# A change to a kernel

A Trainium2 kernel in raw Bass. Each change is traced through the code before it is run; then its result is given, and at the end why.

## The inputs

The reference program's inputs, by name, type and shape:

~~~text
x: float32 [8, 128, 256]
ctx_2048: float32 [8, 128, 256]
mask_Bx1x2048_fk1: float32 [8, 1, 256]
mask_BxS2_bk0: bool [8, 128]
L0_attn_Wq: float32 [256, 256]
L0_attn_bq: float32 [256]
L0_attn_Wk: float32 [256, 256]
L0_attn_bk: float32 [256]
L0_attn_Wv: float32 [256, 256]
L0_attn_bv: float32 [256]
L0_attn_Wo: float32 [256, 256]
L0_attn_bo: float32 [256]
L0_xattn_Wq: float32 [128, 128]
L0_xattn_bq: float32 [128]
L0_xattn_Wk: float32 [128, 128]
L0_xattn_bk: float32 [128]
L0_xattn_Wv: float32 [128, 128]
L0_xattn_bv: float32 [128]
L0_ffn_w_gate: float32 [1024, 256]
L0_ffn_w_up: float32 [1024, 256]
L0_ffn_w_down: float32 [256, 1024]
L1_attn_Wq: float32 [256, 256]
L1_attn_Wk: float32 [256, 256]
L1_attn_Wv: float32 [256, 256]
L1_attn_Wo: float32 [256, 256]
L1_attn_bo: float32 [256]
L1_xattn_wq: float32 [256, 256]
L1_xattn_bq: float32 [256]
L1_xattn_wkv: float32 [512, 256]
L1_xattn_bkv: float32 [512]
L1_xattn_wp: float32 [256, 256]
L1_xattn_bp: float32 [256]
L1_ffn_w_gate: float32 [1024, 256]
L1_ffn_w_up: float32 [1024, 256]
L1_ffn_w_down: float32 [256, 1024]
L2_attn_Wq: float32 [256, 256]
L2_attn_Wk: float32 [256, 256]
L2_attn_Wv: float32 [256, 256]
L2_attn_Wo: float32 [256, 256]
L2_ffn_Wg: float32 [8, 256]
L2_ffn_W1: float32 [896, 256]
L2_ffn_W2: float32 [256, 896]
L2_ffn_W3: float32 [896, 256]
L2_ffn_A1: float32 [8, 32, 256]
L2_ffn_B1: float32 [8, 896, 32]
L2_ffn_A2: float32 [8, 32, 896]
L2_ffn_B2: float32 [8, 256, 32]
L2_ffn_A3: float32 [8, 32, 256]
L2_ffn_B3: float32 [8, 896, 32]
L3_attn_Wq: float32 [256, 256]
L3_attn_Wkv: float32 [256, 128]
L3_attn_Wo: float32 [256, 256]
L3_attn_bo: float32 [256]
L3_xattn_ssm_kernel: float32 [16, 256]
L3_xattn_D: float32 [16]
L3_ffn_w1: float32 [682, 256]
L3_ffn_w3: float32 [682, 256]
L3_ffn_w2: float32 [256, 682]
~~~

## The kernel

This version passes the check below. Parts that the changes do not touch are left out, as marked.

~~~python
from contextlib import ExitStack
import concourse.bass as bass
from concourse import mybir
F32 = mybir.dt.float32
BF = mybir.dt.bfloat16
FR = mybir.dt.float32r
I32 = mybir.dt.int32
U32 = mybir.dt.uint32
U8 = mybir.dt.uint8
ALU = mybir.AluOpType
ACT = mybir.ActivationFunctionType
AX = mybir.AxisListType.X
B, S, D, H = 8, 128, 256, 16
MAGIC = 12582912.0
EXPONENT = 0x7F800000
Q_PARTS = (0, 1, 2, 0, 1, 0)
K_PARTS = (0, 0, 0, 1, 1, 2)
NSTAGE = 12
class Lane:
    def __init__(self, sem):
        self.sem, self.n, self.ops = sem, 0, []
    def __call__(self, f, *after, tick=True):
        if tick:
            self.n += 1
        self.ops.append((f, after, tick))
        return (self.sem, self.n) if tick else None
    def play(self, eng):
        seen = {}
        def wait(after):
            for t in after:
                if t is None:
                    continue
                if isinstance(t, list):
                    wait(t)
                elif seen.get(id(t[0]), 0) < t[1]:
                    seen[id(t[0])] = t[1]
                    eng.wait_ge(t[0], t[1])
        for f, after, tick in self.ops:
# ... lines 39 to 43 left out
    def __init__(self, bufs):
        self.bufs, self.free, self.at = bufs, [[] for _ in bufs], -1
    def take(self):
        self.at = (self.at + 1) % len(self.bufs)
        free, self.free[self.at] = self.free[self.at], None
        assert free is not None
        return self.at, self.bufs[self.at], free
    def done(self, i, *tokens):
        self.free[i] = list(tokens)
def build(nc, IN, OUT, stop=NSTAGE):
    ctx = ExitStack()
    with ctx:
        def sb(name, shape, dt=F32):
            return ctx.enter_context(nc.sbuf_tensor(name, shape, dt))
        def sem(name):
            return ctx.enter_context(nc.semaphore(name))
        V, A, PL, PE = (Lane(sem(n)) for n in ("s_vec", "s_act", "s_pool", "s_pe"))
        SP = Lane(None)
        loads = {}
        def dma(name, out, in_, *after):
            if name not in loads:
                loads[name] = [sem("d_" + name), 0]
            s = loads[name]
            s[1] += 16
            SP(lambda e: e.dma_start(out, in_).then_inc(s[0], 16), *after, tick=False)
            return (s[0], s[1])
        def mm(out, lhsT, rhs, start, stop, *after, tick=False):
            return PE(lambda e: e.matmul(out, lhsT, rhs, start=start, stop=stop, skip_group_check=True),
                      *after, tick=tick)
        def tr(out, in_, ident, *after, tick=False):
            return PE(lambda e: e.transpose(out, in_, ident), *after, tick=tick)
        psum = [ctx.enter_context(nc.psum_tensor(f"bank{i}", [128, 512], F32)) for i in range(8)]
# ... lines 76 to 118 left out
        def shared(suffix, kinds):
            with ExitStack() as c:
                return [c.enter_context(nc.sbuf_tensor(n + suffix, shape, dt)) for n, (shape, dt) in
                        zip(("oT", "QS", "KS", "wB"), kinds)]
        oT, QS, KS, wB = shared("", (([128, 2, B * S], F32), ([128, H, B * S], BF), ([128, H, B * S], BF),
                                     ([128, 8192], F32)))
        oTr, QSr, KSr, wBr = shared("r", (([128, 2, B * S], FR), ([128, 8192], FR), ([128, 8192], FR),
                                          ([128, 8192], FR)))
        G = KS[:, :, :].rearrange("p h t -> p (h t)").bitcast(F32)
        G2 = QS[:, :, :].rearrange("p h t -> p (h t)").bitcast(F32)
        ctok = oT[:, :, :].rearrange("p c t -> p (c t)").rearrange("p (b d) -> p b d", b=B)
        scr = {n: nc.dram_tensor(n, (3, 128 * 2048), BF, kind="Internal").ap() for n in ("scrq", "scrk")}
        scrm = nc.dram_tensor("scrm", (1, 2048), BF, kind="Internal").ap()
        scr["scrk4"] = nc.dram_tensor("scrk4", (3, 64 * 1024), BF, kind="Internal").ap()
# ... lines 133 to 138 left out
        def load(name, region, off, src, shape, *after):
            buf = {"A": wA, "B": wB}.get(region, region) if isinstance(region, str) else region
            n = 1
            for k in shape:
                n *= k
            dst = buf[:, off:off + n]
            if len(shape) == 2:
                dst = dst.rearrange("p (a b) -> p a b", a=shape[0])
                src = src.rearrange("(a p) b -> p a b", p=128)
            return dst, dma(name, dst, src, *after)
        W, later = {}, []
        def load_next():
            if later:
                key, f = later.pop(0)
                W[key] = f()
        t_mh = V(lambda e: e.memset(mhalf[:, :], -0.5))
        hfree = [[] for _ in range(4)]
        def layernorm(bs):
            return ln_scale(bs, ln_stats(bs))
        def ln_stats(bs):
            g0, g1 = bs[0], bs[-1] + 1
            for b in bs:
                t = V(lambda e, b=b: e.bn_stats(stats[:, b, :], x[:, b, :]), xt[b])
                t = V(lambda e, b=b: e.bn_aggr(mv[:, b, :], stats[:, b, :]), t)
            t = V(lambda e: e.tensor_scalar(ve[:, g0:g1], mv[:, g0:g1, 1], 1e-5, None, ALU.add), t)
            return PL(lambda e: e.tensor_tensor(rstd[:, g0:g1], ve[:, g0:g1], mhalf[:, g0:g1], ALU.pow), t, t_mh)
        def ln_scale(bs, t):
            th = {}
            for b in bs:
                th[b] = V(lambda e, b=b: e.tensor_scalar(
                    hr[:, b % 4, :], x[:, b, :], mv[:, b, 0:1], rstd[:, b:b + 1], ALU.subtract, ALU.mult),
                    t, hfree[b % 4])
            return th
        def to_features(src, th, dst, pairs, *after, ring=banks, off=0):
            out = {}
            for p in pairs:
                i, bk, fr = ring.take()
                for k, b in enumerate((2 * p, 2 * p + 1)):
                    for c in range(2):
                        tp = tr(bk[:, k * 256 + c * 128:k * 256 + c * 128 + 128],
                                src[:, b % 4, c * 128:c * 128 + 128], ident[:, :], fr, th[b], t_c0,
                                tick=(k + c == 2))
                    hfree[b % 4] = [tp]
                hfree[(2 * p) % 4] = [tp]
                t = A(lambda e, bk=bk, p=p: e.copy(
                    dst[:, :, p * 256 - off:p * 256 + 256 - off].rearrange("q c (b t) -> q b c t", b=2),
                    bk[:, :].rearrange("q (b c t) -> q b c t", b=2, c=2)), tp, *after)
                ring.done(i, t)
                out[2 * p] = out[2 * p + 1] = t
            return out
        lnt = {}
        def features(hf, dst, ring=banks, ahead=True):
            if hf == 0:
                lnt.clear()
                lnt.update(layernorm(range(0, 4)))
            elif not ahead:
                lnt.update(layernorm(range(4, 8)))
            tT = to_features(hr, lnt, dst, (2 * hf, 2 * hf + 1), ring=ring)
            if hf == 0 and ahead:
                lnt.update(layernorm(range(4, 8)))
            return tT
        ready, begun = {}, set()
        def pair_features(p):
            begun.add(p)
            t = ln_stats(range(2 * p, 2 * p + 2))
            yield
            th = ln_scale(range(2 * p, 2 * p + 2), t)
            yield
            ready.update(to_features(hr, th, hT, (p,)))
        def half_features(hf):
            todo = [[p for p in (2 * n, 2 * n + 1) if p not in begun] for n in range(2)]
            if hf == 0 and todo[0]:
                lnt.update(layernorm(range(2 * todo[0][0], 2 * todo[0][-1] + 2)))
            if todo[hf]:
                ready.update(to_features(hr, lnt, hT, todo[hf]))
            if hf == 0 and todo[1]:
                lnt.update(layernorm(range(2 * todo[1][0], 2 * todo[1][-1] + 2)))
            if hf == 1:
                begun.clear()
            return ready
        def add_bias(bc, th, t_b):
            for b in range(B):
                xt[b] = [PL(lambda e, b=b: e.tensor_tensor(x[:, b, :], x[:, b, :], bc[:, :], ALU.add), th[b], t_b)]
        def residual(p, i, bk, tp):
            t = V(lambda e: e.tensor_tensor(x[:, 2 * p:2 * p + 2, :], x[:, 2 * p:2 * p + 2, :],
                                            bk[:, :].rearrange("q (b d) -> q b d", b=2), ALU.add),
                  tp, xt[2 * p], xt[2 * p + 1])
            banks.done(i, t)
            xt[2 * p] = xt[2 * p + 1] = [t]
            return t
        def down(p, src, nk, w, t_src, t_w):
            i, bk, fr = banks.take()
            for k, b in enumerate((2 * p, 2 * p + 1)):
                for c in range(nk):
                    tp = mm(bk[:, k * 256:k * 256 + 256], src[:, c, b * S:b * S + S], w[:, c, :], c == 0,
                            c == nk - 1, fr, t_src, t_w, tick=(c == nk - 1 and k == 1))
            residual(p, i, bk, tp)
            return tp
# ... lines 237 to 266 left out
        def stack_read(*args):
            g = stack_steps(*args)
            while True:
                try:
                    next(g)
                except StopIteration as end:
                    return end.value
# ... lines 274 to 276 left out
        def advance():
            for g in list(active):
                try:
                    next(g)
                except StopIteration:
                    active.remove(g)
        def begin(head, steps, started=False):
            if not started:
                for _ in head(0):
                    pass
            active.append(head(1))
            for _ in range(steps):
                advance()
        def attention(bs, nt, kr, kc, mrow, kv, scale, t_stack, t_v, place, use, t_free, mask=None, maskT=None,
                      beside=None, ended=None):
            N = 128 * nt
# ... lines 293 to 297 left out
            def rows_unit(b, u):
# ... lines 299 to 310 left out
                for k in range(hpb):
                    h = g * hpb + k
                    tp = mm(bk[:, k * N:k * N + N], QS[0:kr, h, cq + tc * 128:cq + tc * 128 + 128],
                            KS[0:kr, kv(h), ck:ck + N], first, k == hpb - 1, fr, t_stack[b],
                            tick=(k == hpb - 1))
                    first = False
# ... lines 317 to 365 left out
            def cols_unit(b, u):
# ... lines 367 to 374 left out
                for k in range(hpb):
                    h = g * hpb + k
                    tp = mm(bk[:, k * N:k * N + N], KS[0:kc, kv(h), ck + s_ * 128:ck + s_ * 128 + 128],
                            QS[0:kc, h, cq:cq + N], first, k == hpb - 1, fr, t_stack[b], t_max[b],
                            tick=(k == hpb - 1))
                    first = False
# ... lines 381 to 390 left out
            def norm(b, jj, bi, ub, tpv):
                ui, ut, uf = Uring.take()
                t = A(lambda e: e.copy(ut[:, :], ub[:, :]), tpv, uf)
                ubanks.done(bi, t)
                yield
                i, bk, fr = banks.take()
                for q in range(4):
                    s_ = q * 128 if nt == 1 else (q % 2) * 256 + (q // 2) * 128
                    tp = tr(bk[:, q * 128:q * 128 + 128], ut[:, s_:s_ + 128], ident[:, :], fr, t, tick=(q == 3))
                Uring.done(ui, tp)
                yield from use(b, jj, i, bk, tp)
# ... lines 402 to 416 left out
        def heads16(b, i, bk, tp):
            s_ = b % 2
            v = bk[:, :].rearrange("p (h r) -> p h r", r=32)
            t = V(lambda e: e.reciprocal(rec[:, s_, :], v[:, :, 16]), tp, recfree[s_])
            t = V(lambda e: e.tensor_tensor(ot[:, s_, :].rearrange("p (h d) -> p h d", d=16), v[:, :, 0:16],
                                            rec[:, s_, :].unsqueeze(2).broadcast_to([128, 16, 16]), ALU.mult),
                  t, otfree[s_])
            recfree[s_] = t
            banks.done(i, t)
            return t
        def to_oT(b, t_o, *after):
            i, bk, fr = banks.take()
            for c in range(2):
                tp = tr(bk[:, c * 128:c * 128 + 128], ot[:, b % 2, c * 128:c * 128 + 128], ident[:, :], fr, t_o,
                        tick=(c == 1))
            otfree[b % 2] = [tp]
            t = A(lambda e: e.copy(oT[:, :, b * S:b * S + S], bk[:, 0:256].rearrange("p (c t) -> p c t", c=2)),
                  tp, *after)
            banks.done(i, t)
            return t
# ... lines 437 to 441 left out
            def _(e):
                SP.play(e)
                for s_, n in loads.values():
                    e.wait_ge(s_, n)
            @block.vector
            def _(e):
                V.play(e)
            @block.scalar
            def _(e):
                A.play(e)
            @block.gpsimd
            def _(e):
                PL.play(e)
            @block.tensor
            def _(e):
                PE.play(e)
# ... lines 458 to 481 left out
        K0 = scr["scrk"].rearrange("p (f t) -> f p t", t=2048)
        t_stack, t_v = {}, {}
        def l0x_kv(hf):
            t_k = []
            for p in (2 * hf, 2 * hf + 1):
                i, bk, fr = banks.take()
                tp = mm(bk[:, :], xwk, ctok[:, 2 * p:2 * p + 2, :], True, True, fr, t_xw, t_ctok, tick=True)
                t_k.append(split3(bk[:, :], bias[:, 7:8], K0[:, :, p * 512:p * 512 + 512], tp, i, t_bias)[0])
            for b in range(4 * hf, 4 * hf + 4):
                i, bk, fr = banks.take()
                for s_ in range(2):
                    tp = mm(bk[:, s_ * 128:s_ * 128 + 128], ctok[:, b, s_ * 128:s_ * 128 + 128], xwv, True, True, fr,
                            t_xw, t_ctok, tick=(s_ == 1))
                ri, rt, rf = Rring.take()
                t = V(lambda e, rt=rt, bk=bk: e.tensor_tensor(
                    rt[:, 0:256].rearrange("p (s o) -> p s o", s=2), bk[:, 0:256].rearrange("p (s o) -> p s o", s=2),
                    b2_bc[:, 0:128].unsqueeze(1).broadcast_to([128, 2, 128]), ALU.add), tp, rf, t_xw)
                banks.done(i, t)
                for s_ in range(2):
                    o = (b * 2 + s_) * 168
                    t2 = PL(lambda e, rt=rt, o=o, b=b, s_=s_: e.tensor_scalar(
                        vaug[:, o:o + 144].rearrange("p (h r) -> p h r", r=9)[:, :, 0:8],
                        rt[:, s_ * 128:s_ * 128 + 128].rearrange("p (h d) -> p h d", d=8),
                        smc[:, b * 2 + s_:b * 2 + s_ + 1], None, ALU.mult), t, t_va, t_sm0)
                Rring.done(ri, t2)
                t_v[b] = t2
            t_kk = stack_read(f"l0ks{hf}", KS, "scrk", K_PARTS, 8, H, hf * 1024, 1024, 2048, 64 * hf, t_k)
            return t_kk
        kvs = G2.rearrange("p (c t) -> p c t", t=B * S)
        th = {}
        t_ctxv = {}
        for hf in range(2):
            tT = features(hf, hT)
            th = lnt
            c0 = hf * 512
            for ec in range(2):
                zs = []
                for w in (wq, wk, wv):
                    i, bk, fr = banks.take()
                    for dc in range(2):
                        tp = mm(bk[:, :], w[:, dc, ec * 128:ec * 128 + 128], hT[:, dc, c0:c0 + 512], dc == 0, dc == 1,
                                fr, t_w0, tT[4 * hf], tT[4 * hf + 2], tick=(dc == 1))
                    zs.append((i, bk, tp))
                phi = []
                for n, (i, bk, tp) in enumerate(zs[:2]):
                    bcol = bias[:, 2 * n + ec:2 * n + ec + 1]
                    ri, rt, rf = Rring.take()
                    ei, eb, ef = Ering.take()
                    t0 = A(lambda e, eb=eb, bk=bk, bcol=bcol: e.activation(eb[:, :], bk[:, :], ACT.Exp, bias=bcol,
                                                                           scale=1.0), tp, ef, t_bias)
                    t1 = V(lambda e, rt=rt, bk=bk, bcol=bcol: e.tensor_scalar(rt[:, :], bk[:, :], bcol, 0.0, ALU.add,
                                                                              ALU.max), tp, t0, rf, t_bias)
                    banks.done(i, t0, t1)
                    t2 = V(lambda e, rt=rt, eb=eb: e.scalar_tensor_tensor(out=eb[:, :], in0=eb[:, :], scalar=1.0,
                                                                          in1=rt[:, :], op0=ALU.min, op1=ALU.add),
                           t0, t1)
                    Rring.done(ri, t2)
                    phi.append((ei, eb, t2))
                i, bk, tp = zs[2]
                ki, kb, kt = phi[1]
                bcol = bias[:, 4 + ec:5 + ec]
                t3 = V(lambda e, kb=kb, bk=bk, bcol=bcol: e.scalar_tensor_tensor(
                    out=kb[:, :], in0=bk[:, :], scalar=bcol, in1=kb[:, :], op0=ALU.add, op1=ALU.mult), tp, kt)
                banks.done(i, t3)
                ts = []
                for b in range(4 * hf, 4 * hf + 4):
                    ts.append(V(lambda e, b=b, kb=kb, ec=ec: e.tensor_tensor_scan(
                        kvs[:, ec, b * S:b * S + S], ones[:, :], kb[:, (b % 4) * S:(b % 4) * S + S], 0.0,
                        ALU.mult, ALU.add), t3, t_c0))
                Ering.done(ki, ts[-1])
                qi, qb, qt = phi[0]
                t4 = V(lambda e, qb=qb, ec=ec, c0=c0: e.scalar_tensor_tensor(
                    out=kvs[:, 2 + ec, c0:c0 + 512], in0=qb[:, :], scalar=0.25, in1=kvs[:, ec, c0:c0 + 512],
                    op0=ALU.mult, op1=ALU.mult), ts, qt)
                Ering.done(qi, t4)
                t_ctxv[hf] = t4
        add_bias(bo_bc, th, t_bo)
        t_kk = [l0x_kv(0), l0x_kv(1)]
        for p in range(4):
            t_l0 = down(p, kvs[:, 2:4, :], 2, wo, t_ctxv[p // 2], t_wo)
        if stop == 1:
            return finish()
        order = (0, 1, 4, 5, 2, 3, 6, 7)
        def qcol(b):
            return (2 * (b // 4) + b % 2) * 256
        t = V(lambda e: e.tensor_scalar(srow, wB[0:1, 6144:8192], 1.0, 4194304.0, ALU.subtract, ALU.mult), t_sm0, t_l0)
        t = dma("smrow", scrm[:, :], srow, t)
        dma("l0z", QS[49:116, :, 0:512], IN["c_zero"][:, :, 0:512].bitcast(BF).broadcast_to([67, H, 512]), t_l0)
        dma("l0z", QS[0:64, :, 512:1024], IN["c_zero"][:, :, 0:512].bitcast(BF).broadcast_to([64, H, 512]), t_l0)
        t_z = dma("l0z", QS[113:116, :, 512:1024], IN["c_zero"][:, :, 0:512].bitcast(BF).broadcast_to([3, H, 512]), t_l0)
        dma("l0e", KS[52:64, :, :], IN["c_zero"].bitcast(BF).broadcast_to([12, H, 1024]))
        for hf in range(2):
            r = 64 * hf + 48
            dma("l0e", KS[r:r + 1, :, :], scrm[0:1, hf * 1024:hf * 1024 + 1024].unsqueeze(1)
                .broadcast_to([1, H, 1024]), t)
            dma("l0e", QS[r:r + 1, :, hf * 512:hf * 512 + 512], IN["c_one3"][0:1, :, 0:512].bitcast(BF), t_l0)
            t_ext = dma("l0e", KS[r + 1:r + 4, :, :], IN["c_one3"].bitcast(BF))
        t_qs = {}
        def head_l0x(hf):
            th = layernorm(range(4 * hf, 4 * hf + 4))
            if hf == 1:
                yield
            for p in (2 * hf, 2 * hf + 1):
                i, bk, fr = banks.take()
                tp = mm(bk[:, :], xwq, hr[:, (2 * p) % 4:(2 * p) % 4 + 2, :], True, True, fr, t_xw, th[2 * p],
                        th[2 * p + 1], tick=True)
                hfree[(2 * p) % 4] = hfree[(2 * p + 1) % 4] = [tp]
                t_qs[2 * p] = t_qs[2 * p + 1] = split3(bk[:, :], bias[:, 6:7], Q0[:, :, p * 512:p * 512 + 512], tp, i,
                                                       t_bias, last=None if hf else V)[0]
                if p % 2 == 0:
                    for b in (2 * p, 2 * p + 1):
                        q_load(b, t_l0)
                yield
        def q_load(b, *after):
            r = 64 * (b // 4) + 49
            if b % 4 > 1:
                dma(f"l0q{b}", QS[r:r + 3, :, qcol(b):qcol(b) + 256], IN["c_zero"][:, :, 0:256].bitcast(BF).broadcast_to([3, H, 256]), *after)
            t = stack_read(f"l0q{b}", QS[:, :, qcol(b):], "scrq", Q_PARTS, 8, H, b * 256, 256, 2048, r - 49, t_qs[b],
                           *after)
            t_stack[b] = [t, t_kk[b // 4], t_ext, t_z]
        def q_next(b, tp):
            if b % 4 < 2:
                q_load(b + 2, tp)
        o8free = [[], []]
        l0x_bank = {}
        def use_l0x(b, jj, i, bk, tp):
            s_ = b % 2
            v = bk[:, :].rearrange("p (tc g r) -> p tc g r", tc=2, r=32)
            rv = rec[:, s_, :].rearrange("p (tc g) -> p tc g", tc=2)
            t = V(lambda e: e.reciprocal(rv, v[:, :, :, 8]), tp, recfree[s_])
            t = V(lambda e: e.tensor_tensor(rv, rv, smc[:, 2 * b:2 * b + 2].unsqueeze(2).broadcast_to([128, 2, 8]),
                                            ALU.mult), t)
            o = ot[:, s_, :].rearrange("p (tc j d) -> p tc j d", tc=2, d=8)[:, :, 8 * jj:8 * jj + 8, :]
            t = V(lambda e: e.tensor_tensor(o, v[:, :, :, 0:8], rv.unsqueeze(3).broadcast_to([128, 2, 8, 8]),
                                            ALU.mult), t, otfree[s_])
            recfree[s_] = t
            banks.done(i, t)
            if jj == 1:
                yield
                i2, bk2, fr2 = banks.take()
                for tc in range(2):
                    tp = tr(bk2[:, tc * 128:tc * 128 + 128], ot[:, s_, tc * 128:tc * 128 + 128], ident[:, :], fr2, t,
                            tick=(tc == 1))
                otfree[s_] = [tp]
                t = V(lambda e: e.tensor_tensor(x[:, b, :], x[:, b, :], bk2[:, 0:256], ALU.add), tp, xt[b])
                banks.done(i2, t)
                xt[b] = [t]
                if b % 2 == 1 and b // 2 in ():
                    active.append(pair_features(b // 2))
        begin(head_l0x, 1)
        attention(order, 2, 116, 116, 49, lambda h: h, 8 ** -0.5, t_stack, t_v,
                  lambda b: (64 * (b // 4), qcol(b), (b % 4) * 256), use_l0x, t_l0, ended=q_next)
        if stop == 2:
            return finish()
        def upper(out, in_, *after):
            return V(lambda e: e.tensor_copy(out, in_), *after)
        def lower(out, in_, up, *after):
            return V(lambda e: e.tensor_tensor(out, in_, up.bitcast(F32), ALU.subtract), *after)
        hlo = QSr[:, 6144:8192].rearrange("p (c t) -> p c t", c=2)
        def swiglu(ws, dn, nf, gbuf, t_free, prep=None, cols=None, beside=None):
            hhi = oTr
            tT = half_features(0)
            tg = {}
            def terms(a, b):
                return [(a[0], b[0])] + ([(a[0], b[1])] if b[1] is not None else []) + \
                    ([(a[1], b[0])] if a[1] is not None else [])
            def split_h(hf, tT):
                sl = slice(hf * 512, hf * 512 + 512)
                t = upper(hhi[:, :, sl], hT[:, :, sl], tT[4 * hf], tT[4 * hf + 2], t_free)
                return lower(hlo[:, :, sl], hT[:, :, sl], hhi[:, :, sl], t)
            def down2(p):
                hf = p // 2
                g, tgs = gbuf(hf), tg[hf]
                i, bk, fr = banks.take()
                for k, b in enumerate((2 * p, 2 * p + 1)):
                    n = 0
                    for c in range(nf):
                        todo = terms(g, dn)
                        for gp, dp in todo:
                            last = c == nf - 1 and (gp, dp) is todo[-1] or n == len(todo) * nf - 1
                            tp = mm(bk[:, k * 256:k * 256 + 256], gp[:, c, (b % 4) * S:(b % 4) * S + S], dp[:, c, :],
                                     n == 0, last, fr, tgs, dn[2], tick=(last and k == 1))
                            n += 1
                v = x[:, 2 * p:2 * p + 2, :]
                r = bk[:, :].rearrange("q (b d) -> q b d", b=2)
                if cols is None:
                    residual(p, i, bk, tp)
                else:
                    t = V(lambda e: e.scalar_tensor_tensor(out=v, in0=r, scalar=cols[2], in1=v, op0=ALU.mult,
                                                           op1=ALU.add), tp, xt[2 * p], xt[2 * p + 1], ws[0][2](0))
                    banks.done(i, t)
                    xt[2 * p] = xt[2 * p + 1] = [t]
                return tp
            if prep:
                prep(0)
                prep(1)
            t_d = None
            turn = 0 if gbuf(0) is gbuf(1) else 2
            for hf in range(2):
                if hf == 1:
                    tT = half_features(1)
                th = split_h(hf, tT)
                c0 = hf * 512
                ghi, glo = gbuf(hf)
                tg[hf] = []
                for f in range(nf):
                    if prep and hf == 0:
                        prep(f + 2)
                    bs_ = []
                    for w in ws:
                        i, bk, fr = banks.take()
                        n = 0
                        hp = (hhi, hlo)
                        for wi, hi_ in ((0, 0), (0, 1), (1, 0)):
                            if w[wi] is None:
                                continue
                            last = (wi == 1) or (w[1] is None and hi_ == 1)
                            for dc in range(2):
# ... lines 700 to 749 left out
        def l0_prep_all(n):
            if n < 8:
                l0_prep(n)
            if n == 7:
                t_dwp.extend([t_lo[8], t_lo[9]])
# ... lines 755 to 757 left out
        def project_split(hf, w, src, t_src, t_w, dst, bcols=None, sl=None, ring=banks):
# ... lines 759 to 786 left out
        def place16(b):
            return 0, b * S, b * S
        t_oT, after = {}, {}
        def use16(b, jj, i, bk, tp):
            t = heads16(b, i, bk, tp)
            yield
            t_oT[b] = to_oT(b, t)
            if b % 2 == 1:
                yield
                after["t"] = down(b // 2, oT, 2, after["w"], [t_oT[b - 1], t_oT[b]], after["t_w"])
                if b == 3 and after.get("next"):
                    active.append(after.pop("next")(0))
                if b // 2 in after.get("pairs", ()):
                    active.append(pair_features(b // 2))
# ... lines 801 to 806 left out
        def read_stacks():
            while reads:
                for _ in reads.pop(0):
                    pass
        def features_steps(hf, dst):
            th = layernorm(range(4 * hf, 4 * hf + 4))
            if hf == 0:
                lnt.clear()
            lnt.update(th)
            yield
            yield
            return to_features(hr, lnt, dst, (2 * hf, 2 * hf + 1))
        def head_l1(hf):
# ... lines 820 to 826 left out
            def read():
                t_qq = yield from stack_steps(f"l1qs{hf}", QS[:, :, hf * 512:], "scrq", Q_PARTS, 16, H, hf * 512, 512, 1024,
                                              0, t_q, t_l0f)
                t_kk = yield from stack_steps(f"l1ks{hf}", KS[:, :, hf * 512:], "scrk", K_PARTS, 16, H, hf * 512, 512, 1024,
                                              0, t_k, t_l0f)
                for b in range(4 * hf, 4 * hf + 4):
                    t_stack[b] = [t_qq, t_kk, t_ext]
            if hf == 0:
                reads.append(read())
# ... lines 836 to 858 left out
            def bc(ap):
                return ap.unsqueeze(2).broadcast_to([128, nb, 32])
# ... lines 861 to 886 left out
        def mx_weight(n, k):
            src = wB[:, 2048 * n + 512 * k:2048 * n + 512 * k + 512]
            out = src[:, 0:256].bitcast(BF)
            t, _ = mx_quant(mxw, src, 16, 1, 6.0, out, W[f"mw{n}"][1], t_va)
            mx_turns.append((n, k, out, t))
# ... lines 892 to 910 left out
        mx_work = [(n, k) for n in range(3) for k in range(4)]
        t_ext = dma("l1e", KS[96:99, :, :], IN["c_one3"].bitcast(BF), t_l0f)
        def mx_beside():
            if mx_turns:
                mx_turn(*mx_turns.pop(0))
            elif mx_work:
                mx_weight(*mx_work.pop(0))
# ... lines 918 to 932 left out
        def rowscale(amax, t):
            w = amax.shape[-1] // 2
            t = V(lambda e: e.tensor_scalar(amax[:, 0:w], amax[:, 0:w], 1.0 / 127.0, 1e-8, ALU.mult, ALU.max), t)
            return V(lambda e: e.reciprocal(amax[:, w:2 * w], amax[:, 0:w]), t)
# ... lines 937 to 990 left out
        def quant8(src, scol, t, out, t_free):
            t = V(lambda e: e.tensor_reduce(scol[:, 0:1], src, AX, ALU.max, apply_absolute_value=True), t, t_free)
            t = rowscale(scol, t)
            ri, rt, rf = Rring.take()
            t = V(lambda e: e.tensor_scalar(rt[:, 0:256], src, scol[:, 1:2], MAGIC, ALU.mult, ALU.add), t, rf)
            t = V(lambda e: e.tensor_scalar(out, rt[:, 0:256], MAGIC, None, ALU.subtract), t)
            Rring.done(ri, t)
            return t
        hqT = wA[:, 0:1024].bitcast(BF).rearrange("p (c t) -> p c t", c=2)
        scales = sc[:, 0, :]
        def qrow(b):
            o = 512 * (b // 4) + 256 * (b % 2)
            return hT[:, (b % 4) // 2, o:o + 256]
# ... lines 1004 to 1007 left out
        def head_l1x(hf):
# ... lines 1009 to 1056 left out
            def read():
                t_qq = yield from stack_steps(f"l1xqs{hf}", QS[:, :, hf * 512:], "scrq", Q_PARTS, 16, H, hf * 512, 512,
                                              1024, 0, t_q, t_l1a)
                t_kk = yield from stack_steps(f"l1xks{hf}", KS[:, :, hf * 512:], "scrk", K_PARTS, 16, H, hf * 512, 512,
                                              1024, 0, t_k, t_l1a)
                for b in bs:
                    t_stack[b] = [t_qq, t_kk, t_ext]
                yield from values(bs, cwv, cT, [t_ctxT, t_l1a], t_x1, add=b2_bc[:, :])
            if hf == 0:
# ... lines 1066 to 1068 left out
        after.update(w=ao, t_w=t_a1, next=head_l1x)
        read_stacks()
        begin(head_l1, 5, True)
        attention(range(B), 1, 96, 99, 96, lambda h: h, 0.25, t_stack, t_v, place16, use16, t_l0f, mask=cmask[:, 0, :],
                  maskT=cmask[:, 1, :], beside=l1_beside)
        while q8s or len(t_q8) < 2:
# ... lines 1075 to 1078 left out
        read_stacks()
        begin(head_l1x, 6, True)
        def use_l1x(b, jj, i, bk, tp):
            s_ = b % 2
# ... lines 1083 to 1106 left out
            xt[b] = [t]
        attention(range(B), 1, 96, 99, 96, lambda h: h, 0.25, t_stack, t_v, place16, use_l1x, t_l1a,
                  beside=lambda n: mx_beside())
        while mx_work or mx_turns:
# ... lines 1111 to 1149 left out
        def head_l2(hf):
# ... lines 1151 to 1155 left out
            def read():
                t_qq = yield from stack_steps(f"l2qs{hf}", QS[:, :, hf * 512:], "scrq", Q_PARTS, 16, H, hf * 512, 512,
                                              1024, 0, t_q, t_l1f)
                t_kk = yield from stack_steps(f"l2ks{hf}", KS[:, :, hf * 512:], "scrk", K_PARTS, 16, H, hf * 512, 512,
                                              1024, 0, t_k, t_l1f)
                for b in range(4 * hf, 4 * hf + 4):
                    t_stack[b] = [t_qq, t_kk, t_ext]
            if hf == 0:
                reads.append(read())
# ... lines 1165 to 1178 left out
        def mx_hq(b):
            qi, q8, qf = qh.take()
            t, tv = mx_quant(mxh, hr[:, b % 4, :], 8, 3, 7.5, q8, lnh[b], qf, t_l1x)
            hfree[b % 4] = [tv]
            hqs[b] = (qi, q8, t)
        def mx_hT(b):
            qi, q8, t = hqs.pop(b)
            i, bk, fr = ubanks.take()
            bb = bk[:, 0:128].bitcast(BF)
            for c in range(2):
                tp = tr(bb[:, c * 128:c * 128 + 128], q8[:, c * 128:c * 128 + 128], identb[:, :], fr, t, tick=(c == 1))
            qh.done(qi, tp)
            t = A(lambda e, b=b, bb=bb: e.copy(xqT[:, :, b * S:b * S + S], bb.rearrange("p (c t) -> p c t", c=2)), tp,
                  t_l1x)
            ubanks.done(i, t)
            hqs[b] = t
# ... lines 1195 to 1209 left out
        def mx_inter(b):
            ni, it, nf_ = inter.take()
            for hh, (ei, eb, t1, (i, bk, tp)) in enumerate(gates.pop(b)):
                t1 = V(lambda e, it=it, hh=hh, eb=eb, bk=bk: e.tensor_tensor(
                    it[:, hh * 512:hh * 512 + 512], eb[:, :], bk[:, :], ALU.mult), t1, tp, nf_, t_l1x)
                banks.done(i, t1)
                Ering.done(ei, t1)
            inters[b] = (ni, it, t1)
        def mx_round(b):
            ni, it, t1 = inters.pop(b)
            oi, ob, of = qout.take()
            t, tv = mx_quant(mxi, it, 32, 3, 7.5, ob[:, 0:1024], t1, of, t_l1x)
            inter.done(ni, tv)
            quants[b] = (oi, ob, t)
# ... lines 1224 to 1272 left out
        if stop == 6:
            return finish()
        t_ext = dma("l2e", KS[96:99, :, :], IN["c_one3"].bitcast(BF), t_l1f)
        read_stacks()
        later.append(("w1", lambda: load("l2m", "B", 0, IN["l2_w1"], [2, 896])))
# ... lines 1278 to 1286 left out
        after.update(w=ao, t_w=t_a2, pairs=())
        begin(head_l2, 6, True)
        attention(range(B), 1, 96, 99, 96, lambda h: h, 0.25, t_stack, t_v, place16, use16, t_l1f,
                  beside=lambda n: n > 1 and load_next())
        while later:
# ... lines 1292 to 1358 left out
        RW = [G2[:, 7168 + 512 * k:7680 + 512 * k] for k in range(2)]
        MK = [[vaug[:, 512 * (2 * k + c):512 * (2 * k + c) + 512] for c in range(2)] for k in range(2)]
        AM = [G[:, 7168 + 512 * c:7680 + 512 * c] for c in range(2)]
# ... lines 1362 to 1377 left out
            for b in bs:
                for c in range(2):
                    tp = mm(bk[:, (b % 4) * 8:(b % 4) * 8 + 8], hT[:, c, b * S:b * S + S], wg[:, c, :], c == 0, c == 1,
                            fr, ts, t_m2, tick=(c == 1 and b % 4 == 3))
            t = V(lambda e, bk=bk: e.tensor_copy(lg[:, :, :], bk[:, 0:32].rearrange("p (b e) -> p b e", e=8)), tp,
                  t_used)
            ring.done(i, t)
            tm = [V(lambda e, k=k: e.max(mx8[:, k, :], lg[:, k, :]), t) for k in range(4)]
            ti = [V(lambda e, k=k: e.max_index(ix8[:, k, :], mx8[:, k, :], lg[:, k, :]), tm) for k in range(4)]
            t = V(lambda e: e.tensor_copy(ixf[:, :, :], ix8[:, :, :]), ti)
            for k in range(2):
                t1 = V(lambda e, k=k: e.tensor_tensor(
                    oh[:, :, k, :], iota8[:, :].unsqueeze(1).broadcast_to([128, 4, 8]),
                    ixf[:, :, k:k + 1].broadcast_to([128, 4, 8]), ALU.is_equal), t, t_c1)
            t = V(lambda e: e.tensor_tensor(rw[:, :, 0:1], mx8[:, :, 1:2], mx8[:, :, 0:1], ALU.subtract), tm)
            t = A(lambda e: e.activation(rw[:, :, 1:2], rw[:, :, 0:1], ACT.Exp), t)
            t = V(lambda e: e.tensor_scalar(rw[:, :, 0:1], rw[:, :, 1:2], 1.0, None, ALU.add), t)
            t = V(lambda e: e.reciprocal(rw[:, :, 2:3], rw[:, :, 0:1]), t)
            t = V(lambda e: e.tensor_tensor(rw[:, :, 3:4], rw[:, :, 2:3], rw[:, :, 1:2], ALU.mult), t)
            for k in range(2):
                t = V(lambda e, k=k: e.tensor_tensor(rwo[:, :, k, :], oh[:, :, k, :],
                                                     rw[:, :, 2 + k:3 + k].broadcast_to([128, 4, 8]), ALU.mult), t, t1)
            yield
            i, bk, fr = ring.take()
            i2, bk2, fr2 = ring.take()
            for b in range(4):
                tp = tr(bk[0:16, b * 128:b * 128 + 128], oh[:, b, :, :].rearrange("p k e -> p (k e)"), ident[:, :], fr,
                        t1, tick=(b == 3))
            for b in range(4):
                tp2 = tr(bk2[0:16, b * 128:b * 128 + 128], rwo[:, b, :, :].rearrange("p k e -> p (k e)"), ident[:, :],
                         fr2, t, tick=(b == 3))
            t_oh = A(lambda e, bk=bk: e.copy(ohT[:, :], bk[0:16, :]), tp, t_used)
            ring.done(i, t_oh)
            t = A(lambda e, bk2=bk2: e.copy(rwT[0][:, :], bk2[0:16, :]), tp2, t_used)
            ri, rt, rf = Rring.take()
            t = V(lambda e, bk2=bk2, rt=rt: e.tensor_tensor(rt[0:16, :], bk2[0:16, :], rwT[0][:, :], ALU.subtract), t,
                  rf)
            ring.done(i2, t)
            t = V(lambda e, rt=rt: e.tensor_copy(rwT[1][:, :], rt[0:16, :]), t)
            t_rw = V(lambda e, rt=rt: e.tensor_tensor(rwT[2][:, :], rt[0:16, :], rwT[1][:, :], ALU.subtract), t)
            Rring.done(ri, t_rw)
            routed[hf] = (ts, t_oh, t_rw)
        for hf in range(2):
            for b in range(4 * hf, 4 * hf + 4):
                active.append(l2x(b, ready[b]))
                advance()
                if b == 0:
                    lnt.update(layernorm(range(4, 8)))
            if hf == 0:
                ready.update(features(1, hT))
                active.append(router(0))
        while active:
            advance()
        t_l2x = (PE.sem, PE.n)
        if stop == 8:
            return finish()
        cw3 = ctxT[:, :, :, :].rearrange("p c b t -> p (c b t)")
        hcT = cw3[:, 0:1024].rearrange("p (c t) -> p c t", c=2)
        oq, t_a3 = load("l3a", cw3, 1024, IN["l3_wq"], [2, 256], t_l2x)
        okk, t_a3 = load("l3a", cw3, 1536, IN["l3_wk"], [2, 64])
        ov, t_a3 = load("l3a", cw3, 1664, IN["l3_wv"], [2, 64])
        t_a3 = dma("l3a", bo_bc[:, :], IN["l3_bo"].partition_broadcast(128), t_l2x)
        th3 = {}
        K4 = scr["scrk4"].rearrange("p (f t) -> f p t", t=1024)
        def head_l3(hf):
            bs = range(4 * hf, 4 * hf + 4)
            ps = (2 * hf, 2 * hf + 1)
            ring = banks if hf else ubanks
            th = layernorm(bs)
            th3.update(th)
            yield
            yield
            tT = to_features(hr, th, hT, ps, ring=ring)
            ts = [tT[4 * hf], tT[4 * hf + 2]]
            if hf == 1:
                add_bias(bo_bc, th3, t_a3)
            yield
            tc_ = {}
            for b in bs:
                cw = sc[:, 0, 4 * b:4 * b + 4]
                t = V(lambda e, b=b, cw=cw: e.tensor_reduce(cw[:, 0:1], hr[:, b % 4, :], AX, ALU.add,
                                                            apply_absolute_value=True), th[b])
                t = A(lambda e, cw=cw: e.activation(cw[:, 1:2], cw[:, 0:1], ACT.Exp, scale=-1.0), t)
                t = V(lambda e, cw=cw: e.tensor_scalar(cw[:, 2:3], cw[:, 1:2], 1.0, None, ALU.add), t)
                t = V(lambda e, cw=cw: e.reciprocal(cw[:, 3:4], cw[:, 2:3]), t)
                tc_[b] = V(lambda e, b=b, cw=cw: e.tensor_scalar(hr[:, b % 4, :], hr[:, b % 4, :], cw[:, 3:4], None,
                                                                 ALU.mult), t, hfree[b % 4])
            yield
            yield
            tT2 = to_features(hr, tc_, hcT, ps, ring=ring, off=512 * hf)
            ts2 = [tT2[4 * hf], tT2[4 * hf + 2]]
            yield
            t_q = yield from project_split(hf, oq, hcT, ts2, t_a3, scrq, sl=slice(0, 512), ring=ring)
            i, bk, fr = ring.take()
            for dc in range(2):
                tp = mm(bk[0:64, :], okk[:, dc, :], hT[:, dc, hf * 512:hf * 512 + 512], dc == 0, dc == 1, fr, ts, t_a3,
                        tick=(dc == 1))
            pi, pt, pf = Pring.take()
            ri, rt, rf = Rring.take()
            t0 = A(lambda e, bk=bk: e.copy(pt[0:64, 0, :], bk[0:64, :]), tp, pf)
            t1 = V(lambda e, bk=bk: e.tensor_tensor(rt[0:64, :], bk[0:64, :], pt[0:64, 0, :], ALU.subtract), t0, rf)
            ring.done(i, t1)
            t2 = A(lambda e: e.copy(pt[0:64, 1, :], rt[0:64, :]), t1)
            t3 = PL(lambda e: e.tensor_tensor(pt[0:64, 2, :], rt[0:64, :], pt[0:64, 1, :], ALU.subtract), t2)
            t_k = dma(f"part{pi}", K4[:, :, hf * 512:hf * 512 + 512], pt[0:64, :, :], t3)
            Pring.done(pi, t_k)
            Rring.done(ri, t3)
            yield
            def read():
                t_qq = yield from stack_steps(f"l3qs{hf}", QS[:, :, hf * 512:], "scrq", Q_PARTS, 16, H, hf * 512, 512,
                                              1024, 0, t_q, t_l2m)
                t_kk = yield from stack_steps(f"l3ks{hf}", KS[:, :, hf * 512:], "scrk4", K_PARTS, 16, 4, hf * 512, 512,
                                              1024, 0, t_k, t_l2m)
                for b in bs:
                    i, bk, fr = banks.take()
                    for dc in range(2):
                        tp = mm(bk[:, 0:64], hT[:, dc, b * S:b * S + S], ov[:, dc, :], dc == 0, dc == 1, fr, ts, t_a3,
                                tick=(dc == 1))
                    for g in range(4):
                        o = vaug[:, b * 288:b * 288 + 272].rearrange("p (g r) -> p g r", g=4)[:, g, :]\
                            .rearrange("p (k r) -> p k r", r=17)[:, :, 0:16]
                        t = A(lambda e, o=o, bk=bk, g=g: e.copy(
                            o, bk[:, g * 16:g * 16 + 16].unsqueeze(1).broadcast_to([128, 4, 16])), tp, t_va)
                    banks.done(i, t)
                    t_v[b] = t
                    t_stack[b] = [t_qq, t_kk, t_al]
                    yield
            if hf == 0:
                reads.append(read())
            else:
                yield from read()
        for hf in range(2):
            bs = range(4 * hf, 4 * hf + 4)
            c0 = hf * 512
            while active:
                advance()
            ts, t_oh, t_rw = routed[hf]
            t_MK, t_RW = {}, {}
            for k in range(2):
                for c in range(2):
                    i, bk, fr = banks.take()
                    tp = mm(bk[:, :], rep[:, k, c * 128:c * 128 + 128], ohT[:, :], True, True, fr, t_oh, t_c1,
                            tick=True)
                    t_MK[k, c] = A(lambda e, k=k, c=c, bk=bk: e.copy(MK[k][c], bk[:, :]), tp, t_half, t_l2x)
                    banks.done(i, t_MK[k, c])
                i, bk, fr = banks.take()
                for n in range(3):
                    tp = mm(bk[:, :], rsel[:, k, :], rwT[n][:, :], n == 0, n == 2, fr, t_rw, t_c1, tick=(n == 2))
                t_RW[k] = A(lambda e, k=k, bk=bk: e.copy(RW[k], bk[:, :]), tp, t_half, t_l2x)
                banks.done(i, t_RW[k])
            t_rows[:] = [tp]
            am = {}
            for n, (w, dst) in enumerate(((a1, a1s), (a3, a3s))):
                for c in range(2):
                    i, bk, fr = banks.take()
                    for dc in range(2):
                        tp = mm(bk[:, :], w[:, dc, c * 128:c * 128 + 128], hT[:, dc, c0:c0 + 512], dc == 0, dc == 1,
# ... lines 1535 to 1549 left out
            def second(f, bs_):
                for (i, bk, wb, d0, d1, n) in bs_:
                    for c in range(2):
                        tp = mm(bk[:, :], wb[:, c, f * 128:f * 128 + 128], (d0, d1)[c], False, c == 1, am[n, c][1],
                                t_used[f], tick=(c == 1))
                gate(f, 1, X1, bs_, tp, True)
# ... lines 1556 to 1682 left out
        def add_D():
            h = len(t_T0)
            t_T0.append(V(lambda e: e.scalar_tensor_tensor(out=T0[:, h, 0:128], in0=anti, scalar=sml[:, h:h + 1],
                                                           in1=T0[:, h, 0:128], op0=ALU.mult, op1=ALU.add), W["t_T"][1]))
        after.update(w=ao, t_w=t_ao, pairs=(0,1,2,3))
        begin(head_l3, 5, True)
        attention(range(B), 1, 102, 105, 102, lambda h: h // 4, 0.25, t_stack, t_v, place16, use16, t_l2m, mask=wmask[:, :],
                  maskT=wmask[:, :], beside=tern_beside)
        while tern:
# ... lines 1692 to 1705 left out
        for hf in range(2):
# ... lines 1707 to 1752 left out
def _order(w, heads, d):
    import numpy as np
    return np.ascontiguousarray(w.reshape(heads, d, *w.shape[1:]).swapaxes(0, 1).reshape(w.shape))
def _bf(a):
    import numpy as np
    u = np.ascontiguousarray(a, dtype=np.float32).view(np.uint32).astype(np.uint64)
    return ((u + 0x7FFF + ((u >> 16) & 1)) >> 16).astype(np.uint16)
def _parts(a):
    import numpy as np
    a, rows = a.astype(np.float32), []
    for _ in range(3):
        rows.append(_bf(a))
        a = a - (rows[-1].astype(np.uint32) << 16).view(np.float32)
    return rows
def _constants():
# ... lines 1768 to 1788 left out
    c["c_iota"] = np.tile(np.arange(8, dtype=np.float32), (128, 1))
# ... lines 1790 to 1857 left out
def kernel(**inputs):
# ... lines 1859 to 1864 left out
    args = {n: nc.dram_tensor("in_" + n, a.shape, _mybir.dt.from_np(a.dtype), kind="ExternalInput").ap()
            for n, a in arrays.items()}
    out = nc.dram_tensor("out_x", (8, 128, 256), _mybir.dt.float32, kind="ExternalOutput").ap()
# ... lines 1868 to 1871 left out
~~~

## The check

Each version is built for the chip and then run in the instruction-level simulator with its race detector on. The run must end, and the outputs must be finite and agree with the reference within bounds. A version can fail by a data race, a semaphore race, a deadlock, NaN or inf, wrong values, a read of memory that it has not written, or a refusal by the build. The simulator fills memory that was never written with NaN and refuses most reads of bytes that still belong to an earlier tile.

## Change 1, to the kernel above

~~~diff
--- before.py
+++ after.py
@@ -598,7 +598,7 @@
                 dma(f"l0q{b}", QS[r:r + 3, :, qcol(b):qcol(b) + 256], IN["c_zero"][:, :, 0:256].bitcast(BF).broadcast_to([3, H, 256]), *after)
             t = stack_read(f"l0q{b}", QS[:, :, qcol(b):], "scrq", Q_PARTS, 8, H, b * 256, 256, 2048, r - 49, t_qs[b],
                            *after)
-            t_stack[b] = [t, t_kk[b // 4], t_ext, t_z]
+            t_stack[b] = [t, t_kk, t_ext, t_z]
         def q_next(b, tp):
             if b % 4 < 2:
                 q_load(b + 2, tp)
@@ -1443,10 +1443,11 @@
             bs = range(4 * hf, 4 * hf + 4)
             ps = (2 * hf, 2 * hf + 1)
             ring = banks if hf else ubanks
+            rest = (2, 2) if hf else (3, 2)
             th = layernorm(bs)
             th3.update(th)
-            yield
-            yield
+            for _ in range(rest[0]):
+                yield
             tT = to_features(hr, th, hT, ps, ring=ring)
             ts = [tT[4 * hf], tT[4 * hf + 2]]
             if hf == 1:
@@ -1462,8 +1463,8 @@
                 t = V(lambda e, cw=cw: e.reciprocal(cw[:, 3:4], cw[:, 2:3]), t)
                 tc_[b] = V(lambda e, b=b, cw=cw: e.tensor_scalar(hr[:, b % 4, :], hr[:, b % 4, :], cw[:, 3:4], None,
                                                                  ALU.mult), t, hfree[b % 4])
-            yield
-            yield
+            for _ in range(rest[1]):
+                yield
             tT2 = to_features(hr, tc_, hcT, ps, ring=ring, off=512 * hf)
             ts2 = [tT2[4 * hf], tT2[4 * hf + 2]]
             yield
~~~

### Trace

1. The hunks, in order.
 - Hunk 1, `q_load`: the third-layer-0 token list becomes `[t, t_kk, t_ext, t_z]`. It touches the waits of the L0x score matmuls, which read `QS[0:116]` and `KS[0:116]`.
 - Hunk 2, `head_l3`: a tuple `rest`, `(2, 2)` for hf 1 and `(3, 2)` for hf 0. The yields between `layernorm` and the first `to_features` become 3 for hf 0 and stay 2 for hf 1.
 - Hunk 3, `head_l3`: the yields before the second `to_features` become `rest[1]`, which is 2 in both halves, as before.

2. Is the nested list legal as a wait? `t_kk = [l0x_kv(0), l0x_kv(1)]` is a two-element list. The element `t_kk[b // 4]` already stood in the same place. `play` has `if isinstance(t, list): wait(t)`, so the nesting is walked to any depth. Each member is whatever `stack_read` returned, a form that the wait already took. The body of `stack_steps` is left out, but its return type does not change.

3. Is the name right? `q_load` is a closure of `build`, where `t_kk` is the list. The names `t_kk` in `l0x_kv` and in the `read` generators are local to those functions. For b = 0 the old wait was on `t_kk[0]`; the new one covers both. For b = 4 it was `t_kk[1]`; now both.

4. What does the wider wait protect? The matmul has `kr = kc = 116`, so it reads KS partitions 0 to 115 at columns `ck = (b % 4) * 256`. Half 0 fills KS from partition 0 and half 1 from partition 64 (`64 * hf`). Batch 0 therefore reads bytes that `l0ks1` writes, multiplied by zero rows of QS. Waiting on both halves orders this read after both loads. No wait was dropped: `t`, `t_ext` and `t_z` remain.

5. Could the added wait make a cycle? `l0x_kv(1)` puts its DMAs on `SP` before `order` is defined, hence before every `q_load` and every L0x score matmul. Its inputs are `t_k` from `split3` on banks filled from `ctok`, also traced earlier. PE waits on work that is earlier in all queues. Values of a DMA semaphore are waited at a full total, `s[1] += 16` each time, and no increment changes. No cycle follows.

6. Hunk 3 by hand: hf 0 gives `range(2)`, hf 1 gives `range(2)`. The generated order between those points is the old one.

7. Hunk 2 for hf 1: `rest[0] = 2`, so `begin(head_l3, 5, True)` drives `head(1)` through the same five points as before.

8. Hunk 2 for hf 0: three yields, one more `advance` before `to_features(hr, th, hT, ps, ring=ring)` on `ubanks`. Could `hr` be overwritten meanwhile? `ln_scale` writes `hr[:, b % 4, :]` guarded only by `hfree`, and `to_features` records its reader there only after the gap. A second layernorm traced in the gap would not wait for the transposes. `head_l3(1)` is that candidate, and it is appended by `begin`, after `head_l3(0)` has to be done if its `reads` entry is to serve. No printed line of the MoE loop writes `hr`.

9. Do tokens follow the move? `th[b]`, `fr`, `hfree` and `ring.done` are all taken when the instruction is traced, so later tracing yields later but consistent waits. `to_features` takes and returns each `ubanks` slot without a yield inside. The destination `hT[:, :, 0:512]` is overwritten with no `*after`; its readers in the MoE's half 0 are PE matmuls, and the copy waits for the transposes' `tp` on PE. The skill page on TensorE says matmuls start and complete in program order, so every earlier-issued matmul reader has finished. Moving the copy later only adds to that set.

10. Can `head_l3(0)` fail to end in time? Its tail does `reads.append(read())`, and `read_stacks` drains only what is there. One more step is needed. The calls that start and advance it lie in lines left out (gate and the rest of the MoE loop), so the number of steps offered cannot be counted. `advance` removes a generator on `StopIteration`, and nothing printed counts exact steps for hf 0. This stays unclosed, but no printed line makes it fail.

11. Weighing: hunk 1 only adds an ordering, hunk 3 is neutral, and hunk 2 shifts traced work by one step with its tokens intact. The riskiest access is the delayed read of `hr` and write of `hT` in `head_l3(0)`; `tr(..., fr, th[b], t_c0, ...)` and the copy's `tp` order it. The forecast is a pass, with the unseen step count as the remaining doubt.

Verdict before the run: it passes the check (chance of passing: 77 in 100).

### Result

The version passed the check.

## Why change 1 passed

A near version read memory that it had not written, or went out of bounds:

~~~text
RuntimeError: Attempt to read data for sbuf tensor KS (id: 57) accessed memory that's partially uninitialized
~~~

From that version to this one:

~~~diff
--- before.py
+++ after.py
@@ -557,5 +557,5 @@
                 t_ctxv[hf] = t4
         add_bias(bo_bc, th, t_bo)
-        t_kk = [l0x_kv(0)]
+        t_kk = [l0x_kv(0), l0x_kv(1)]
         for p in range(4):
             t_l0 = down(p, kvs[:, 2:4, :], 2, wo, t_ctxv[p // 2], t_wo)
@@ -599,5 +599,5 @@
             t = stack_read(f"l0q{b}", QS[:, :, qcol(b):], "scrq", Q_PARTS, 8, H, b * 256, 256, 2048, r - 49, t_qs[b],
                            *after)
-            t_stack[b] = [t, t_kk[b // 4], t_ext, t_z]
+            t_stack[b] = [t, t_kk, t_ext, t_z]
         def q_next(b, tp):
             if b % 4 < 2:
@@ -629,8 +629,5 @@
                 if b % 2 == 1 and b // 2 in ():
                     active.append(pair_features(b // 2))
-        for _ in head_l0x(0):
-            pass
-        t_kk.append(l0x_kv(1))
-        begin(head_l0x, 1, True)
+        begin(head_l0x, 1)
         attention(order, 2, 116, 116, 49, lambda h: h, 8 ** -0.5, t_stack, t_v,
                   lambda b: (64 * (b // 4), qcol(b), (b % 4) * 256), use_l0x, t_l0, ended=q_next)
~~~

The easiest place to break is the L0x score matmul of batch 0. It reads `KS[0:kr, kv(h), ck:ck + N]` with `kr` 116, so its contraction spans both stacks. `l0x_kv(hf)` reads its stack into KS from partition `64 * hf`, six parts of 8 rows: 0 to 47 for half 0, 64 to 111 for half 1. Zero rows of QS cancel the other half arithmetically, but its bytes are still read.

The rule, from the code and the message: every KS row in that span must be written before the first score matmul. `t_stack[b] = [t, t_kk, t_ext, t_z]` enforces it, since `play` walks nested lists and waits on both halves, and both calls are traced before any `q_load`.

The near version called `l0x_kv(1)` only after `head_l0x(0)` and gave batch 0 `t_kk[b // 4]`, the half 0 token alone. The message names KS as partially uninitialized; the rows are likely 64 to 111.

The kernel before the change also waited on `t_kk[b // 4]`. No printed wait there names half 1's load for batch 0's matmul; tracing `l0x_kv(1)` earlier put that load on `SP` ahead of the loads that `t_z` and `t` name. The extra yield in `head_l3(0)` only delays trace order; its tokens travel with it.

On a chip. No chip run of this version is shown, and a pass in the simulator leaves that open.

The trace in hindsight. The forecast was right. Step 4 decided it: batch 0 "reads bytes that `l0ks1` writes, multiplied by zero rows of QS", which is the read that the near version's run caught. It could have added that the earlier kernel had no printed wait that names that load for batch 0. Step 10 rested on left-out lines, since the calls that start and advance `head_l3(0)` are not printed; the pass settles that doubt for the simulator. Step 8's view of the gap also leaned on the unprinted part of that loop; the pass shows no fault there.

To carry over. When a matmul's partition span covers rows filled by several loads, check that its waits cover every one of them, even where zero rows in the other operand cancel the values, and especially when a load is moved later.
